# A change to a kernel

A Trainium2 kernel in Tile for eight cores. Each change is traced through the code before it is run; then its result is given, and at the end why.

## The inputs

From the reference program:

~~~python
kernel_name = 'mk_decoder_postln_d1_seqx_r4_24ba00'
~~~

The reference program's inputs, by name, type and shape, before any split over the cores:

~~~text
x: bfloat16 [8, 256, 256]
ctx_1024: bfloat16 [8, 256, 256]
L0_attn_W_kv: bfloat16 [256, 64]
L0_attn_g_kv: bfloat16 [64]
L0_attn_W_kdec: bfloat16 [64, 256]
L0_attn_W_vdec: bfloat16 [64, 256]
L0_attn_W_q: bfloat16 [256, 128]
L0_attn_W_qdec: bfloat16 [128, 256]
L0_attn_W_krope: bfloat16 [256, 512]
L0_attn_W_qrope: bfloat16 [128, 512]
L0_attn_W_o: bfloat16 [256, 256]
L0_xattn_W: bfloat16 [256, 256]
L0_xattn_b: bfloat16 [256]
L0_ffn_Wg: bfloat16 [256, 8]
L0_ffn_bg: bfloat16 [8]
L0_ffn_W1: bfloat16 [8, 256, 1024]
L0_ffn_b1: bfloat16 [8, 1024]
L0_ffn_W2: bfloat16 [8, 1024, 256]
L0_ffn_b2: bfloat16 [8, 256]
~~~

## The kernel

This version passes the check below.

~~~python
import numpy as np
import ml_dtypes
import concourse.bass as bass
import concourse.tile as tile
from concourse import mybir
from concourse.libnrt import PhysicalAddress, get_dma_mask_from_physical, logical_to_physical_core_id
BF = mybir.dt.bfloat16
F32 = mybir.dt.float32
F16 = mybir.dt.float16
I32 = mybir.dt.int32
U32 = mybir.dt.uint32
AF = mybir.ActivationFunctionType
OP = mybir.AluOpType
AX = mybir.AxisListType
ET = mybir.EngineType
CORES = ("core_a", "core_b", "hbm")
def input_shard_spec():
    return {"x": (CORES, None, None), "ctx_1024": (CORES, None, None)}
def _tables():
    inv = 1.0 / 10000.0 ** (np.arange(0, 32, 2, dtype=np.float32) / 32)
    fr = np.outer(np.arange(256, dtype=np.float32), inv)
    cos = np.cos(np.concatenate([fr, fr], -1)).T
    sin = np.sin(np.concatenate([fr, fr], -1)).T.copy()
    sin[:16] *= -1
    cos, sin = np.tile(cos, (4, 1)), np.tile(sin, (4, 1))
    rope = np.concatenate([cos, sin], 1).reshape(128, 2, 2, 128).transpose(0, 2, 1, 3).reshape(128, 512)
    return [rope.astype(ml_dtypes.bfloat16)]
def kernel(tc, ins, outs):
    nc = tc.nc
    PE, ACT, DVE, POOL, SP = nc.tensor, nc.scalar, nc.vector, nc.gpsimd, nc.sync
    ctx_ = []
    def open_(g):
        p = g.__enter__()
        ctx_.append(g)
        return p
    sb = open_(tc.sbuf_pool(name="sb", bufs=1))
    wk = open_(tc.sbuf_pool(name="wk", bufs=3))
    pb = open_(tc.psum_pool(name="pb", bufs=2))
    po = open_(tc.psum_pool(name="po", bufs=3))
    pj = open_(tc.psum_pool(name="pj", bufs=1))
    def big(dt=F32):
        return pb.tile([128, 2, 512] if dt == F32 else [128, 2, 1024], dt, tag="big", name="big")
    def small(dt=F32):
        return po.tile([128, 512] if dt == F32 else [128, 1024], dt, tag="small", name="small")
    (c_rope,) = [nc.inline_tensor(m, name="ctab%d" % i) for i, m in enumerate(_tables())]
    def load(eng, name, shape, src):
        t = sb.tile(shape, BF, name=name)
        eng.dma_start(out=t[:], in_=src)
        return t
    def kp(w):
        return ins[w].rearrange("(k p) n -> p k n", p=128)
    sched = tc.manual_schedule()
    sched.__enter__()
    ACT.preload_act_table_set("natural_log_exp_and_others")
    wz = sb.tile([128, 512], BF, name="wz")
    DVE.memset(wz[:], 0.0)
    onest = sb.tile([128, 128], BF, name="onest")
    DVE.memset(onest[:], 1.0)
    identt = sb.tile([128, 128], BF, name="identt")
    maskt = sb.tile([128, 128], BF, name="maskt")
    lowert = sb.tile([128, 128], BF, name="lowert")
    ident, lower, ones = identt[:], lowert[:], onest[:]
    POOL.affine_select(ident, ones, [[-1, 128]], OP.is_equal, 0.0, base=0, channel_multiplier=1)
    POOL.affine_select(maskt[:], wz[:, 0:128], [[1, 128]], OP.is_ge, -1e30, base=0, channel_multiplier=-1)
    x_sb = load(SP, "x_sb", [128, 2, 256], ins["x"][0].rearrange("(t p) d -> p t d", p=128))
    wkv = sb.tile([128, 2, 128], BF, name="wkv")
    DVE.memset(wkv[:], 0.0)
    SP.dma_start(out=wkv[:, :, 0:64], in_=kp("L0_attn_W_kv"))
    wq = load(SP, "wq", [128, 2, 128], kp("L0_attn_W_q"))
    wqr = load(SP, "wqr", [128, 1, 512], kp("L0_attn_W_qrope"))
    wkr = load(SP, "wkr", [128, 2, 512], kp("L0_attn_W_krope"))
    w1r = load(SP, "w1r", [8, 1024], ins["L0_ffn_W1"][:, 0, :])
    wqd = load(POOL, "wqd", [128, 256], ins["L0_attn_W_qdec"][:, :])
    wkd = load(POOL, "wkd", [64, 256], ins["L0_attn_W_kdec"][:, :])
    gkv = sb.tile([128, 1], BF, name="gkv")
    DVE.memset(gkv[:], 0.0)
    POOL.dma_start(out=gkv[0:64, :], in_=ins["L0_attn_g_kv"].rearrange("(p o) -> p o", o=1))
    wqdP = sb.tile([128, 16, 32], BF, name="wqdP")
    wkdP = sb.tile([128, 16, 32], BF, name="wkdP")
    DVE.memset(wqdP[:], 0.0)
    DVE.memset(wkdP[:], 0.0)
    POOL.tensor_copy(wqdP[:, :, 0:16], wqd[:].rearrange("p (h i) -> p h i", i=16))
    POOL.tensor_copy(wkdP[0:64, :, 0:16], wkd[:].rearrange("p (h i) -> p h i", i=16))
    xb = load(POOL, "xb", [128, 256], ins["L0_xattn_b"][:].partition_broadcast(128))
    b2 = load(POOL, "b2", [8, 256], ins["L0_ffn_b2"][:, :])
    wg = load(POOL, "wg", [128, 2, 8], kp("L0_ffn_Wg"))
    bg = load(POOL, "bg", [1, 8], ins["L0_ffn_bg"].rearrange("(o n) -> o n", o=1))
    w1n = sb.tile([8, 1024], BF, name="w1n")
    w1d = nc.dram_tensor("w1d", [8, 1024], BF)
    rope = load(SP, "rope", [128, 2, 2, 128], c_rope.rearrange("p (t c n) -> p t c n", t=2, c=2))
    wvd = sb.tile([128, 256], BF, name="wvd")
    DVE.memset(wvd[:], 0.0)
    SP.dma_start(out=wvd[0:64, :], in_=ins["L0_attn_W_vdec"][:, :])
    c_sb = load(SP, "c_sb", [128, 2, 256], ins["ctx_1024"][0].rearrange("(t p) d -> p t d", p=128))
    wo = load(SP, "wo", [128, 2, 256], kp("L0_attn_W_o"))
    xw = load(SP, "xw", [128, 2, 256], kp("L0_xattn_W"))
    pm32 = sb.tile([128, 2], F32, name="pm32")
    DVE.tensor_reduce(pm32[:], ident.rearrange("p (a b j) -> p b a j", b=2, j=16), AX.XY, OP.add)
    epsk = sb.tile([128, 1], F32, name="epsk")
    DVE.memset(epsk[:], 1e-6)
    epsl = sb.tile([128, 1], F32, name="epsl")
    DVE.memset(epsl[:], 1e-5)
    vaug = sb.tile([128, 2, 16, 17], BF, name="vaug")
    DVE.memset(vaug[:, :, :, 16:17], 1.0)
    caug = sb.tile([128, 2, 16, 17], BF, name="caug")
    DVE.memset(caug[:, :, :, 16:17], 1.0)
    w1 = sb.tile([128, 8, 2, 1024], BF, name="w1")
    w2 = sb.tile([128, 8, 8, 256], BF, name="w2")
    def load_w1(e):
        if e < 8:
            SP.dma_start(out=w1[:, e], in_=ins["L0_ffn_W1"][e].rearrange("(k p) f -> p k f", p=128))
    def load_w2(e):
        if e < 8:
            SP.dma_start(out=w2[:, e], in_=ins["L0_ffn_W2"][e].rearrange("(j p) d -> p j d", p=128))
    load_w1(0)
    load_w1(1)
    def shift_w1(e):
        POOL.dma_start(out=w1[:, e], in_=w1d[e].partition_broadcast(128).unsqueeze(1).to_broadcast([128, 2, 1024]), accum_op=OP.add)
        SP.dma_start(out=w1[0:1, e, 0], in_=ins["L0_ffn_b1"][e].rearrange("(o n) -> o n", o=1))
        load_w1(e + 4)
        load_w2(e + 2)
    def transposed(dst_of, src, evac):
        ps = small(BF)
        for k in range(2):
            PE.transpose(ps[:, k * 128:k * 128 + 128], src[:, k * 128:k * 128 + 128], ident)
        evac(dst_of, ps[:, 0:256].rearrange("p (k n) -> p k n", k=2))
    def vcopy(d, s):
        DVE.tensor_copy(d, s)
    def acopy(d, s):
        ACT.copy(d, s)
    xT = sb.tile([128, 2, 256], BF, name="xT")
    junkp = pj.tile([128, 512], F32, name="junkp")
    def fill(n, w=512):
        for _ in range(n):
            PE.matmul(junkp[:, 0:w], wz[:, 0:128], wz[:, 0:w], start=True, stop=True)
    fill(5)
    transposed(xT[:, :, 0:128], x_sb[:, 0], acopy)
    transposed(xT[:, :, 128:256], x_sb[:, 1], vcopy)
    def rot(w, k, name):
        r = sb.tile([128, k, 512], BF, name=name)
        wv = w[:].rearrange("p k (h s i) -> p (k h) s i", s=2, i=16)
        rv = r[:].rearrange("p k (h s i) -> p (k h) s i", s=2, i=16)
        DVE.tensor_copy(rv[:, :, 0, :], wv[:, :, 1, :])
        DVE.tensor_copy(rv[:, :, 1, :], wv[:, :, 0, :])
        return r
    fill(1)
    pkt = big()
    pk = pkt[:, 0, 0:256]
    for k in range(2):
        PE.matmul(pk, wkv[:, k], xT[:, k], start=(k == 0), stop=(k == 1))
    pq = small()
    for k in range(2):
        PE.matmul(pq[:, 0:256], wq[:, k], xT[:, k], start=(k == 0), stop=(k == 1))
    sq = sb.tile([128, 256], BF, name="sq")
    ACT.activation(sq[:], pk, AF.Square)
    qcT = sb.tile([128, 256], BF, name="qcT")
    wqrR = rot(wqr, 1, "wqrR")
    DVE.tensor_copy(qcT[:], pq[:, 0:256])
    wkrR = rot(wkr, 2, "wkrR")
    pm = big()
    PE.matmul(pm[:, 0, 0:256], ones, sq[:], start=True, stop=True)
    fill(1)
    lnr = sb.tile([128, 256], F32, name="lnr")
    ACT.activation(lnr[:], pm[:, 0, 0:256], AF.Ln, bias=epsk[:], scale=1.0 / 64)
    rinv = sb.tile([128, 256], F32, name="rinv")
    ACT.activation(rinv[:], lnr[:], AF.Exp, scale=-0.5)
    kvT = sb.tile([128, 256], BF, name="kvT")
    SC1 = float(1.0 / np.sqrt(48.0))
    qkR = [sb.tile([128, 4, 2, 128], BF, name="qkR%d" % t) for t in range(2)]
    qkC = [sb.tile([128, 4, 2, 128], BF, name="qkC%d" % t) for t in range(2)]
    def unit_mm(t, g):
        ts = slice(t * 128, t * 128 + 128)
        gs = slice(g * 128, g * 128 + 128)
        ps = small()
        for i in range(2):
            for k in range(2):
                PE.matmul(ps[:, i * 256 + 128:i * 256 + 256], (wkrR if i else wkr)[:, k, gs], xT[:, k, ts],
                          start=(k == 0), stop=(k == 1))
        for i in range(2):
            PE.matmul(ps[:, i * 256:i * 256 + 128], (wqrR if i else wqr)[:, 0, gs], qcT[:, ts], start=True, stop=True)
        return ps
    def unit_raw(ps):
        raw = wk.tile([128, 512], BF, name="roperaw")
        ACT.copy(raw[:], ps[:])
        return raw
    def unit_rope(t, g, raw, via_act):
        if via_act:
            raw = unit_raw(raw)
        tmp = wk.tile([128, 512], BF, name="ropetmp")
        DVE.tensor_tensor(tmp[:].rearrange("p (c a n) -> p c a n", c=2, a=2), raw[:].rearrange("p (c a n) -> p c a n", c=2, a=2),
                          rope[:, t].unsqueeze(2).to_broadcast([128, 2, 2, 128]), OP.mult)
        return lambda: DVE.tensor_tensor(qkR[t][:, g].rearrange("p a n -> p (a n)"), tmp[:, 0:256], tmp[:, 256:512], OP.add)
    def unit(t, g, via_act):
        return unit_rope(t, g, unit_mm(t, g), via_act)
    def content(t, gp):
        ts = slice(t * 128, t * 128 + 128)
        pc = small()
        for gi in range(2):
            g = 2 * gp + gi
            o = pc[:, gi * 256:gi * 256 + 256]
            PE.matmul(o[:, 0:128], wqdP[:, 4 * g:4 * g + 4, :].rearrange("p h i -> p (h i)"), qcT[:, ts], start=True, stop=True)
            PE.matmul(o[:, 128:256], wkdP[:, 4 * g:4 * g + 4, :].rearrange("p h i -> p (h i)"), kvT[:, ts], start=True, stop=True)
        ACT.copy(qkC[t][:, 2 * gp:2 * gp + 2].rearrange("p b c n -> p (b c n)"), pc[:])
    def values(t):
        pv = small()
        PE.matmul(pv[:, 0:256], kvT[:, t * 128:t * 128 + 128], wvd[:], start=True, stop=True)
        ACT.copy(vaug[:, t, :, 0:16], pv[:, 0:256].rearrange("p (h i) -> p h i", i=16))
    def self_scores(t, todo):
        w = 128 * (t + 1) * len(todo[0][1])
        tiles = [big() for _ in todo]
        for ps, (rp, gps) in zip(tiles, todo):
            nm = 128 * len(gps)
            for ri in range(2):
                PE.matmul(ps[:, ri, 0:nm], ident, maskt[:].unsqueeze(1).to_broadcast([128, len(gps), 128]), start=True, stop=False)
        gps = todo[0][1]
        for kb in range(t, -1, -1):
            for gi, g in enumerate(gps):
                c0 = (gi + len(gps) * (kb != t)) * 128
                for src, first in ((qkC, True), (qkR, False)):
                    for ps, (rp, _) in zip(tiles, todo):
                        for ri in range(2):
                            r = 32 * (2 * rp + ri)
                            PE.matmul(ps[:, ri, c0:c0 + 128], src[kb][r:r + 32, g, 1, :], src[t][r:r + 32, g, 0, :],
                                      start=first and kb != t, stop=not first and (kb != t or gi == len(gps) - 1))
        res = []
        for ps, (rp, gps) in zip(tiles, todo):
            P = wk.tile([128, 2, w], BF, name="P%d" % t, bufs=4)
            ACT.activation(P[:], ps[:, :, 0:w], AF.Exp, scale=SC1)
            res.append((rp, gps, P))
        return res
    def self_av(t, o, rp, gps, P):
        nb = t + 1
        for ri in range(2):
            for gi, g in enumerate(gps):
                h = 4 * g + 2 * rp + ri
                for kb in range(nb):
                    c0 = (gi + len(gps) * (kb != t)) * 128
                    PE.matmul(o[:, h * 17:h * 17 + 17], P[:, ri, c0:c0 + 128], vaug[:, kb, h, :], start=(kb == 0), stop=(kb == nb - 1))
    rec = sb.tile([128, 4, 16], F32, name="rec")
    x1b = sb.tile([128, 2, 256], BF, name="x1b")
    x1T = sb.tile([128, 2, 256], BF, name="x1T")
    x2b = sb.tile([128, 2, 256], BF, name="x2b")
    x2T = sb.tile([128, 2, 256], BF, name="x2T")
    def ln_stats(z):
        st = wk.tile([128, 6], F32, name="st")
        DVE.bn_stats(st[:], z)
        mv = wk.tile([128, 2], F32, name="mv")
        DVE.bn_aggr(mv[:], st[:])
        return mv
    def ln_rstd(mv):
        rs = wk.tile([128, 1], F32, name="rs")
        ACT.activation(rs[:], mv[:, 1:2], AF.Ln, bias=epsl[:], scale=1.0)
        rs2 = wk.tile([128, 1], F32, name="rs2")
        ACT.activation(rs2[:], rs[:], AF.Exp, scale=-0.5)
        return rs2
    def ln_apply(out, z, mv, rs2):
        DVE.tensor_scalar(out, z, mv[:, 0:1], rs2[:], OP.subtract, OP.mult)
    def post(t, which, o):
        w, res, dst, dstT = ((wo, x_sb, x1b, x1T), (xwT, x1b, x2b, x2T))[which]
        ov = o[:, 0:272].rearrange("p (h i) -> p h i", i=17)
        rc = rec[:, 2 * which + t, :]
        DVE.reciprocal(rc.unsqueeze(2), ov[:, :, 16:17])
        att = wk.tile([128, 256], BF, name="att")
        DVE.tensor_tensor(att[:].rearrange("p (h i) -> p h i", i=16), ov[:, :, 0:16],
                          rc.unsqueeze(2).to_broadcast([128, 16, 16]), OP.mult)
        yield
        attT = wk.tile([128, 2, 128], BF, name="attT")
        transposed(attT[:], att[:], vcopy)
        yield
        pz = small()
        PE.matmul(pz[:, 0:256], ident, res[:, t], start=True, stop=False)
        if which:
            PE.matmul(pz[:, 0:256], ident, xb[:], start=False, stop=False)
        for k in range(2):
            PE.matmul(pz[:, 0:256], attT[:, k], w[:, k], start=False, stop=(k == 1))
        mv = ln_stats(pz[:, 0:256])
        yield
        rs2 = ln_rstd(mv)
        ln_apply(dst[:, t], pz[:, 0:256], mv, rs2)
        yield
        transposed(dstT[:, :, t * 128:t * 128 + 128], dst[:, t], vcopy)
        yield
    def x_scores(t, g, rp):
        ps = big()
        for par in range(2):
            for kb in range(2):
                c0 = (par * 2 + kb) * 128
                for ri in range(2):
                    r = 32 * (2 * rp + ri)
                    PE.matmul(ps[:, ri, c0:c0 + 128], ctxM[par][r:r + 32, g, kb * 128:kb * 128 + 128],
                              x1T[r:r + 32, g, t * 128:t * 128 + 128], start=True, stop=True)
        P = wk.tile([128, 2, 512], BF, name="Px", bufs=4)
        ACT.activation(P[:], ps[:], AF.Exp, scale=0.25)
        return P
    def x_av(t, o, g, rp, P):
        for ri in range(2):
            for par in range(2):
                h = 8 * g + 2 * (2 * rp + ri) + par
                for kb in range(2):
                    c0 = (par * 2 + kb) * 128
                    PE.matmul(o[:, h * 17:h * 17 + 17], P[:, ri, c0:c0 + 128], caug[:, kb, h, :], start=(kb == 0), stop=(kb == 1))
    ctxM = [sb.tile([128, 2, 256], BF, name="ctxM%d" % i) for i in range(2)]
    xwT = sb.tile([128, 2, 256], BF, name="xwT")
    b2T = sb.tile([128, 2, 8], F32, name="b2T")
    ctxT = sb.tile([128, 2, 256], BF, name="ctxT")
    every = [sb.tile([128, 8, 256], BF, name="every%d" % t) for t in range(2)]
    def prep_ctx():
        for t in range(2):
            transposed(ctxT[:, :, t * 128:t * 128 + 128], c_sb[:, t], vcopy)
        for i in range(2):
            POOL.tensor_scalar(ctxM[i][:], ctxT[:], pm32[:, i:i + 1], None, OP.mult)
    def prep_misc():
        for t in range(2):
            transposed(xwT[:, :, t * 128:t * 128 + 128], xw[:, t], vcopy)
        pbt = small(BF)
        for k in range(2):
            PE.transpose(pbt[:, k * 8:k * 8 + 8], b2[:, k * 128:k * 128 + 128], ident[0:8, 0:8])
        DVE.tensor_copy(b2T[:], pbt[:, 0:16].rearrange("p (k e) -> p k e", k=2))
    iota5 = sb.tile([128, 512], F16, name="iota5")
    iota8 = sb.tile([128, 8], F32, name="iota8")
    mx = sb.tile([128, 2, 8], F32, name="mx")
    ix = sb.tile([128, 2, 8], U32, name="ix")
    oh = sb.tile([128, 2, 2, 2, 8], BF, name="oh")
    ohs = sb.tile([128, 2, 2, 8], BF, name="ohs")
    eg0 = sb.tile([128, 8], BF, name="eg0")
    dl = sb.tile([128, 2], F32, name="dl")
    wts = sb.tile([128, 2, 2], F32, name="wts")
    ee = sb.tile([128, 2], F32, name="ee")
    e1 = sb.tile([128, 2], F32, name="e1")
    junk = sb.tile([128, 2], F32, name="junk")
    def route(t):
        pg = small()
        for k in range(2):
            PE.matmul(pg[:, 0:8], x2T[:, k, t * 128:t * 128 + 128], wg[:, k], start=(k == 0), stop=False)
        PE.matmul(pg[:, 0:8], ones[0:1, :], bg[:], start=False, stop=True)
        DVE.max(mx[:, t], pg[:, 0:8])
        DVE.max_index(ix[:, t], mx[:, t], pg[:, 0:8])
        if t:
            DVE.tensor_tensor(dl[:], mx[:, :, 1], mx[:, :, 0], OP.subtract)
            ACT.activation(ee[:], dl[:], AF.Exp)
            ACT.activation(junk[:], ee[:], AF.Gelu)
        ixb = ix[:, t, 0:2].unsqueeze(2).to_broadcast([128, 2, 8])
        i8b = iota8[:].unsqueeze(1).to_broadcast([128, 2, 8])
        DVE.tensor_tensor(oh[:, t, 0], i8b, ixb, OP.is_equal)
        DVE.tensor_tensor(oh[:, t, 1], i8b, ixb, OP.is_gt)
    def route_sums(t):
        DVE.tensor_tensor(ohs[:, t], oh[:, t, :, 0], oh[:, t, :, 1], OP.add)
        if t == 0:
            DVE.tensor_tensor(eg0[:], ohs[:, 0, 0], ohs[:, 0, 1], OP.add)
    okc = sb.tile([128, 64], F32, name="okc")
    okd = sb.tile([128, 64], F32, name="okd")
    okb = sb.tile([128, 64], BF, name="okb")
    oki = sb.tile([1, 1], I32, name="oki")
    def softmax_check():
        rf = rec[:].rearrange("p a h -> p (a h)")
        POOL.tensor_scalar(okc[:], rf, 1e-30, None, OP.is_ge)
        POOL.tensor_scalar(okd[:], rf, 1e30, None, OP.is_le)
        POOL.tensor_tensor(okb[:], okc[:], okd[:], OP.mult)
    def softmax_flag():
        pf = small()
        PE.matmul(pf[:, 0:64], ones, okb[:], start=True, stop=True)
        DVE.tensor_reduce(oki[:], pf[0:1, 0:64], AX.X, OP.min)
    def load_flag():
        return nc.values_load(oki[0:1, 0:1], min_val=0, max_val=128,
                              skip_runtime_bounds_check_because="count of rows in range")
    def safe_attention():
        qk = sb.tile([128, 2, 2, 4, 2, 128], BF, name="sfqk")
        for t in range(2):
            DVE.tensor_copy(qk[:, 0, t], qkC[t][:])
            DVE.tensor_copy(qk[:, 1, t], qkR[t][:])
        mk = sb.tile([128, 3, 128], BF, name="sfmk")
        DVE.memset(mk[:, 0], 0.0)
        DVE.tensor_copy(mk[:, 1], maskt[:])
        DVE.memset(mk[:, 2], -1e30)
        def at(ap, i):
            return ap[:, bass.ds(i, 1)].rearrange("p a n -> p (a n)")
        mrow = sb.tile([128, 8], F32, name="sfmr")
        def head(which, t, h, o):
            n = 8 if which else 4
            scale = 0.25 if which else SC1
            g, mr = h // n, mrow[:, bass.ds(h % n, 1)]
            qm = wk.tile([128, 2, 128], BF, name="sfq", bufs=1)
            ps = big()
            if which:
                DVE.tensor_scalar(qm[:, 0], x1T[:, bass.ds(g, 1), bass.ds(t * 128, 128)].rearrange("p a n -> p (a n)"), mr, None, OP.mult)
                PE.matmul(ps[:, 0, 0:256], qm[:, 0], at(ctxT[:], g), start=True, stop=True)
            else:
                for c in range(2):
                    q = qk[:, c, bass.ds(t, 1), bass.ds(g, 1), 0, :].rearrange("p a b n -> p (a b n)")
                    DVE.tensor_scalar(qm[:, c], q, mr, None, OP.mult)
                for kb in range(2):
                    d = ps[:, 0, kb * 128:kb * 128 + 128]
                    PE.matmul(d, at(mk[:], 1 - t + kb), ident, start=True, stop=False)
                    for c in range(2):
                        PE.matmul(d, qm[:, c], at(qk[:, c, kb, :, 1, :], g), start=False, stop=(c == 1))
            m = wk.tile([128, 1], F32, name="sfm", bufs=1)
            DVE.tensor_reduce(m[:], ps[:, 0, 0:256], AX.X, OP.max)
            DVE.tensor_scalar(m[:], m[:], -scale, None, OP.mult)
            P = wk.tile([128, 256], BF, name="sfP", bufs=1)
            ACT.activation(P[:], ps[:, 0, 0:256], AF.Exp, bias=m[:], scale=scale)
            pt = big(BF)
            for kb in range(2):
                PE.transpose(pt[:, 0, kb * 128:kb * 128 + 128], P[:, kb * 128:kb * 128 + 128], ident)
            PT = wk.tile([128, 2, 128], BF, name="sfPT", bufs=1)
            DVE.tensor_copy(PT[:], pt[:, 0, 0:256].rearrange("p (k n) -> p k n", n=128))
            for kb in range(2):
                PE.matmul(o[:, bass.ds(h * 17, 17)], PT[:, kb], at((caug if which else vaug)[:, kb], h), start=(kb == 0), stop=(kb == 1))
        for which in range(2):
            w, res, dst, dstT = ((wo, x_sb, x1b, x1T), (xwT, x1b, x2b, x2T))[which]
            n = 8 if which else 4
            DVE.tensor_reduce(mrow[:, 0:n], ident.rearrange("p (r j) -> p r j", r=n), AX.X, OP.add)
            with tc.For_i(0, 2) as t:
                o = small()
                with tc.For_i(0, 16) as h:
                    head(which, t, h, o)
                ov = o[:, 0:272].rearrange("p (h i) -> p h i", i=17)
                rc = wk.tile([128, 16], F32, name="sfrc", bufs=1)
                DVE.reciprocal(rc[:].unsqueeze(2), ov[:, :, 16:17])
                att = wk.tile([128, 256], BF, name="att")
                DVE.tensor_tensor(att[:].rearrange("p (h i) -> p h i", i=16), ov[:, :, 0:16],
                                  rc[:].unsqueeze(2).to_broadcast([128, 16, 16]), OP.mult)
                attT = wk.tile([128, 2, 128], BF, name="attT")
                transposed(attT[:], att[:], vcopy)
                pz = small()
                rt = wk.tile([128, 256], BF, name="sfr", bufs=1)
                DVE.tensor_copy(rt[:], at(res[:], t))
                PE.matmul(pz[:, 0:256], ident, rt[:], start=True, stop=False)
                if which:
                    PE.matmul(pz[:, 0:256], ident, xb[:], start=False, stop=False)
                for k in range(2):
                    PE.matmul(pz[:, 0:256], attT[:, k], w[:, k], start=False, stop=(k == 1))
                mv = ln_stats(pz[:, 0:256])
                z = wk.tile([128, 256], BF, name="sfz", bufs=1)
                ln_apply(z[:], pz[:, 0:256], mv, ln_rstd(mv))
                DVE.tensor_copy(at(dst[:], t), z[:])
                transposed(dstT[:, :, bass.ds(t * 128, 128)], z[:], vcopy)
    G01, G23 = (0, 1), (2, 3)
    jobs = [(g, rp) for g in range(2) for rp in range(2)]
    P0, P1, X0, X1 = [], [], [], []
    def s0(*todo):
        P0.extend(self_scores(0, todo))
    def s1(rp, gps):
        P1.extend(self_scores(1, [(rp, gps)]))
    def xs(t, i):
        (X0, X1)[t].append(jobs[i] + (x_scores(t, *jobs[i]),))
    DVE.tensor_scalar(w1n[:], w1r[:], -1.0, None, OP.mult)
    SP.dma_start(out=w1d[:, :], in_=w1n[:])
    load_w1(2)
    load_w1(3)
    load_w2(0)
    load_w2(1)
    DVE.scalar_tensor_tensor(kvT[:], pk, gkv[:, 0:1], rinv[:], OP.mult, OP.mult)
    POOL.affine_select(lower, ones, [[1, 128]], OP.is_gt, 0.0, base=0, channel_multiplier=-1)
    POOL.iota(iota5[:], [[1, 512]], base=0, channel_multiplier=0, allow_small_or_imprecise_dtypes=True)
    POOL.iota(iota8[:], [[1, 8]], base=0, channel_multiplier=0, allow_small_or_imprecise_dtypes=True)
    a0 = unit(0, 0, False)
    a1 = unit(0, 1, True)
    a0(), a1()
    content(0, 0)
    a0 = unit(0, 2, False)
    a1 = unit(0, 3, True)
    a0(), a1()
    s0((0, G01), (1, G01))
    a0 = unit(1, 0, False)
    psu = unit_mm(1, 1)
    content(0, 1)
    a1 = unit_rope(1, 1, psu, True)
    a0(), a1()
    content(1, 0)
    s0((0, G23), (1, G23))
    values(0)
    a0 = unit(1, 2, False)
    psu = unit_mm(1, 3)
    a0()
    raw = unit_raw(psu)
    s1(0, G01)
    POOL.tensor_copy(caug[:, :, :, 0:16], c_sb[:].rearrange("p t (h i) -> p t h i", i=16))
    for t in range(2):
        POOL.memset(every[t][:, 1:8], 0.0)
    shift_w1(0)
    shift_w1(1)
    prep_ctx()
    o0 = small()
    for a in P0:
        self_av(0, o0, *a)
    content(1, 1)
    p00 = post(0, 0, o0)
    next(p00)
    unit_rope(1, 3, raw, False)()
    s1(1, G01)
    next(p00)
    s1(0, G23)
    values(1)
    next(p00)
    o1 = small()
    self_av(1, o1, *P1[0])
    next(p00)
    s1(1, G23)
    self_av(1, o1, *P1[1])
    fill(2)
    next(p00)
    self_av(1, o1, *P1[2])
    self_av(1, o1, *P1[3])
    xs(0, 0)
    p01 = post(1, 0, o1)
    next(p01)
    xs(0, 1)
    fill(2)
    next(p01)
    prep_misc()
    for e in range(2, 6):
        shift_w1(e)
    xs(0, 2)
    next(p01)
    q0 = small()
    x_av(0, q0, *X0[0])
    next(p01)
    fill(1)
    xs(0, 3)
    x_av(0, q0, *X0[1])
    fill(2)
    next(p01)
    x_av(0, q0, *X0[2])
    xs(1, 0)
    x_av(0, q0, *X0[3])
    p10 = post(0, 1, q0)
    next(p10)
    xs(1, 1)
    fill(2)
    xs(1, 2)
    next(p10)
    q1 = small()
    x_av(1, q1, *X1[0])
    fill(1)
    xs(1, 3)
    x_av(1, q1, *X1[1])
    next(p10)
    fill(1)
    x_av(1, q1, *X1[2])
    fill(1)
    x_av(1, q1, *X1[3])
    p11 = post(1, 1, q1)
    next(p11)
    softmax_check()
    next(p10)
    fill(1)
    next(p11)
    next(p10)
    next(p11)
    softmax_flag()
    route(0)
    fill(2)
    next(p11)
    route_sums(0)
    fill(3)
    safe = load_flag()
    next(p11)
    with tc.If(safe < 128, preferred_fallthrough_block=True, name="safe"):
        safe_attention()
        route(0)
        route_sums(0)
    route(1)
    route_sums(1)
    fill(3)
    x2g = sb.tile([128, 2, 128], BF, name="x2g")
    POOL.memset(x2g[:, :, 0:1], 1.0)
    POOL.tensor_copy(x2g[:, :, 1:128], x2b[:, :, 1:128])
    pr = small()
    gt1 = ohs[:, 1, 1].unsqueeze(1).to_broadcast([128, 2, 8])
    PE.matmul(pr[:, 0:16], ones, ohs[:, 0].rearrange("p a e -> p (a e)"), start=True, stop=False)
    PE.matmul(pr[:, 0:16], ones, ohs[:, 1].rearrange("p a e -> p (a e)"), start=False, stop=True)
    pos = pr[:, 16:32].rearrange("p (t e) -> p t e", t=2)
    PE.matmul(pos, ones, gt1, start=True, stop=False)
    PE.matmul(pos[:, 0], lower, ohs[:, 0, 0], start=False, stop=False)
    PE.matmul(pos[:, 0], ones, ohs[:, 0, 1], start=False, stop=False)
    PE.matmul(pos[:, 1], lower, ohs[:, 1, 0], start=False, stop=False)
    PE.matmul(pos[:, 1], ones, eg0[:], start=False, stop=True)
    fill(3)
    DVE.tensor_scalar(e1[:], ee[:], 1.0, None, OP.add)
    DVE.reciprocal(wts[:, 0], e1[:])
    DVE.tensor_tensor(wts[:, 1], wts[:, 0], ee[:], OP.mult)
    cnti = sb.tile([1, 16], I32, name="cnti")
    psel = sb.tile([128, 2, 2, 8], F32, name="psel")
    DVE.tensor_tensor(psel[:], oh[:, :, 0], pos.unsqueeze(2).to_broadcast([128, 2, 2, 8]), OP.mult)
    pp = sb.tile([128, 2, 2], F32, name="pp")
    DVE.tensor_reduce(pp[:], psel[:], AX.X, OP.add)
    DVE.tensor_scalar(cnti[:, 0:8], pr[0:1, 0:8], 1.0, None, OP.max)
    DVE.tensor_copy(cnti[:, 8:16], pr[0:1, 8:16])
    engs = [ET.PE, ET.Activation]
    _, nreg = nc.values_load_multi_w_load_instructions(
        cnti[0:1, 0:8], engines=engs, min_val=1, max_val=256,
        skip_runtime_bounds_check_because="counts of tokens per expert")
    xgs = [sb.tile([128, 768], BF, name="xgs%d" % k) for k in range(2)]
    for k in range(2):
        POOL.memset(xgs[k][:, 512:768], 0.0)
    m2 = [junkp]
    sel = []
    for t in range(2):
        for r in range(2):
            a = wk.tile([128, 512], BF, name="a0", bufs=4)
            DVE.tensor_scalar(a[:], iota5[:], pp[:, t, r:r + 1], None, OP.is_equal)
            sel.append(a)
    _, oreg = nc.values_load_multi_w_load_instructions(
        cnti[0:1, 8:16], engines=[ET.DVE, ET.Activation], min_val=0, max_val=512,
        skip_runtime_bounds_check_because="prefix sums of counts")
    pxb = big()
    for h in range(2):
        px = [pxb[:, k, 0:256] if h == 0 else small()[:, 0:256] for k in range(2)]
        for i in range(4):
            for k in range(2):
                PE.matmul(px[k], x2b[:, i // 2, 128:256] if k else x2g[:, i // 2], sel[i][:, h * 256:h * 256 + 256], start=(i == 0), stop=(i == 3))
        hs = slice(h * 256, h * 256 + 256)
        DVE.tensor_copy(xgs[0][:, hs], px[0])
        ACT.copy(xgs[1][:, hs], px[1])
    yTs = [sb.tile([128, 768], BF, name="yT%d" % k) for k in range(2)]
    hT = [sb.tile([128, 8, 256], BF, name="hT%d" % i) for i in range(2)]
    m2.append(small())
    PE.matmul(m2[1][:], wz[:, 0:128], wz[:], start=True, stop=True)
    xes = [xgs]
    for e in range(1, 8):
        xe = [sb.tile([128, 256], BF, name="xe%d_%d" % (e, k)) for k in range(2)]
        for k in range(2):
            DVE.tensor_copy(xe[k][:], xgs[k][:, bass.ds(oreg[e], 256)])
        xes.append(xe)
    def mm1(e):
        n = nreg[e]
        s0 = PE.shape_register(e)
        PE.move_shape([s0], [[(1, n)]])
        sa = ACT.shape_register(e)
        ACT.move_shape([sa], [[(1, n), (256, 4)]])
        for jh in range(2):
            ps = big()
            pv = ps[:].rearrange("p b (j n) -> p (b j) n", n=256)
            for jj in range(4):
                j = jh * 4 + jj
                for k in range(2):
                    PE.matmul(pv[:, jj, :].shape_from_register(s0), w1[:, e, k, j * 128:j * 128 + 128],
                              xes[e][k][:, 0:256].shape_from_register(s0), start=(k == 0), stop=(k == 1))
            ACT.activation(hT[e % 2][:, jh * 4:jh * 4 + 4, :].shape_from_register(sa),
                           pv.shape_from_register(sa), AF.Gelu)
    def mm2(e, act):
        s0 = PE.shape_register(e)
        ps = m2[e % 2]
        for dt in range(2):
            for j in range(8):
                PE.matmul(ps[:, dt * 256:dt * 256 + 256].shape_from_register(s0), w2[:, e, j, dt * 128:dt * 128 + 128],
                          hT[e % 2][:, j, :].shape_from_register(s0), start=(j == 0), stop=(j == 7))
        for dt in range(2):
            dst, src = yTs[dt][:, bass.ds(oreg[e], 256)], ps[:, dt * 256:dt * 256 + 256]
            if act and dt:
                ACT.activation(dst, src, AF.Identity, bias=b2T[:, dt, e:e + 1])
            else:
                DVE.tensor_scalar(dst, src, b2T[:, dt, e:e + 1], None, OP.add)
    def combine_matrix(t):
        t0 = wk.tile([128, 512], BF, name="t0")
        t1 = wk.tile([128, 512], BF, name="t1")
        eng = (POOL, DVE)[t]
        eng.tensor_scalar(t0[:], iota5[:], pp[:, t, 0:1], wts[:, 0, t:t + 1], OP.is_equal, OP.mult)
        eng.tensor_scalar(t1[:], iota5[:], pp[:, t, 1:2], wts[:, 1, t:t + 1], OP.is_equal, OP.mult)
        eng.tensor_tensor(T[:, t], t0[:], t1[:], OP.add)
    TT = sb.tile([128, 4, 256], BF, name="TT")
    for e in range(6, 8):
        shift_w1(e)
    T = sb.tile([128, 2, 512], BF, name="T")
    combine_matrix(0)
    mm1(0)
    for e in range(1, 8):
        mm1(e)
        mm2(e - 1, False)
        if e == 2:
            combine_matrix(1)
        if e == 7:
            ACT.preload_act_table_set("natural_log_exp_and_others")
        if e == 6:
            pt = small(BF)
            for s in range(4):
                for t in range(2):
                    PE.transpose(pt[:, s * 256 + t * 128:s * 256 + t * 128 + 128], T[:, t, s * 128:s * 128 + 128], ident)
            DVE.tensor_copy(TT[:], pt[:].rearrange("p (s n) -> p s n", s=4))
    mm2(7, True)
    m2.append(small())
    for _ in range(2):
        PE.matmul(m2[2][:], wz[:, 0:128], wz[:], start=True, stop=True)
    ys = sb.tile([128, 4, 256], BF, name="ys")
    py = small(BF)
    for s in range(4):
        for dt in range(2):
            PE.transpose(py[:, s * 256 + dt * 128:s * 256 + dt * 128 + 128], yTs[dt][:, s * 128:s * 128 + 128], ident)
    pzs = [small() for _ in range(2)]
    for t in range(2):
        PE.matmul(pzs[t][:, 0:256], ident, x2b[:, t], start=True, stop=False)
    DVE.tensor_copy(ys[:, 0:2], py[:, 0:512].rearrange("p (s n) -> p s n", s=2))
    ACT.copy(ys[:, 2:4], py[:, 512:1024].rearrange("p (s n) -> p s n", s=2))
    for t in range(2):
        for s in range(4):
            PE.matmul(pzs[t][:, 0:256], TT[:, s, t * 128:t * 128 + 128], ys[:, s], start=False, stop=(s == 3))
    mine = [e[:, 0] for e in every]
    mv = [None, None]
    mv[0] = ln_stats(pzs[0][:, 0:256])
    rs0 = ln_rstd(mv[0])
    mv[1] = ln_stats(pzs[1][:, 0:256])
    ln_apply(mine[0], pzs[0][:, 0:256], mv[0], rs0)
    ln_apply(mine[1], pzs[1][:, 0:256], mv[1], ln_rstd(mv[1]))
    sched.__exit__(None, None, None)
    out_t = outs[0].rearrange("b (t p) d -> t p b d", p=128)
    with tc.collective(replica_groups=[list(range(8))], shared_outs=[e[:, 1:8] for e in every], sems=8) as cc:
        recv = cc.sems
        for arm in tc.SwitchCoreId([ET.Pool, ET.SP, ET.Activation]):
            rank = arm.logical % 8
            node = arm.node_id_4
            phys = [logical_to_physical_core_id(arm.logical - rank + r, node) for r in range(8)]
            masks = [get_dma_mask_from_physical(p, phys[0]) for p in phys]
            root = PhysicalAddress.from_phys(phys[0], node_id=node)
            if rank:
                for t in range(2):
                    cc.remote_dma(every[t][:, rank], mine[t], remote_sem=recv[4 * t + rank // 2], pid=root.pnc,
                                  routing_id=root.rid, dma_engine_mask=masks[rank])
                continue
            cc.wait_entry_barrier(synchronizes=[e[:, 1:8] for e in every])
            for t in range(2):
                for p in range(4):
                    lo, hi = 2 * p, 2 * p + 2
                    cc.wait_inc(recv[4 * t + p], sum(bin(m).count("1") for m in masks[max(lo, 1):hi]),
                                acquire=[every[t][:, max(lo, 1):hi]])
                    (SP, ACT)[p // 2].dma_start(out=out_t[t][:, lo:hi], in_=every[t][:, lo:hi])
    for g in reversed(ctx_):
        g.__exit__(None, None, None)
~~~

## The check

Each version is built for the chip and then run in the instruction-level simulator with its race detector on. The run must end, and the outputs must be finite and agree with the reference within bounds. A version can fail by a data race, a semaphore race, a deadlock, NaN or inf, wrong values, a read of memory that it has not written, or a refusal by the build. The simulator fills memory that was never written with NaN and refuses most reads of bytes that still belong to an earlier tile. Tile gives a tile its slot at its first write; tiles of one tag take their slots in the order in which the code first writes them, while other ready work may be reordered; a deadlock over slots is found when the kernel is built.

## Change 1, to the kernel above

~~~diff
--- before.py
+++ after.py
@@ -638,62 +638,59 @@
                               xes[e][k][:, 0:256].shape_from_register(s0), start=(k == 0), stop=(k == 1))
             ACT.activation(hT[e % 2][:, jh * 4:jh * 4 + 4, :].shape_from_register(sa),
                            pv.shape_from_register(sa), AF.Gelu)
-    def mm2(e, act):
+    def mm2(e, last):
         s0 = PE.shape_register(e)
-        ps = m2[e % 2]
+        ps = big()[:, :, 0:256] if last else m2[e % 2][:].rearrange("p (b n) -> p b n", b=2)
         for dt in range(2):
             for j in range(8):
-                PE.matmul(ps[:, dt * 256:dt * 256 + 256].shape_from_register(s0), w2[:, e, j, dt * 128:dt * 128 + 128],
+                PE.matmul(ps[:, dt, :].shape_from_register(s0), w2[:, e, j, dt * 128:dt * 128 + 128],
                           hT[e % 2][:, j, :].shape_from_register(s0), start=(j == 0), stop=(j == 7))
         for dt in range(2):
-            dst, src = yTs[dt][:, bass.ds(oreg[e], 256)], ps[:, dt * 256:dt * 256 + 256]
-            if act and dt:
+            dst, src = yTs[dt][:, bass.ds(oreg[e], 256)], ps[:, dt, :]
+            if last and dt:
                 ACT.activation(dst, src, AF.Identity, bias=b2T[:, dt, e:e + 1])
             else:
                 DVE.tensor_scalar(dst, src, b2T[:, dt, e:e + 1], None, OP.add)
     def combine_matrix(t):
         t0 = wk.tile([128, 512], BF, name="t0")
         t1 = wk.tile([128, 512], BF, name="t1")
-        eng = (POOL, DVE)[t]
-        eng.tensor_scalar(t0[:], iota5[:], pp[:, t, 0:1], wts[:, 0, t:t + 1], OP.is_equal, OP.mult)
-        eng.tensor_scalar(t1[:], iota5[:], pp[:, t, 1:2], wts[:, 1, t:t + 1], OP.is_equal, OP.mult)
-        eng.tensor_tensor(T[:, t], t0[:], t1[:], OP.add)
+        POOL.tensor_scalar(t0[:], iota5[:], pp[:, t, 0:1], wts[:, 0, t:t + 1], OP.is_equal, OP.mult)
+        POOL.tensor_scalar(t1[:], iota5[:], pp[:, t, 1:2], wts[:, 1, t:t + 1], OP.is_equal, OP.mult)
+        POOL.tensor_tensor(T[:, t], t0[:], t1[:], OP.add)
     TT = sb.tile([128, 4, 256], BF, name="TT")
     for e in range(6, 8):
         shift_w1(e)
     T = sb.tile([128, 2, 512], BF, name="T")
-    combine_matrix(0)
+    for t in range(2):
+        combine_matrix(t)
     mm1(0)
     for e in range(1, 8):
         mm1(e)
-        mm2(e - 1, False)
-        if e == 2:
-            combine_matrix(1)
         if e == 7:
             ACT.preload_act_table_set("natural_log_exp_and_others")
-        if e == 6:
-            pt = small(BF)
-            for s in range(4):
-                for t in range(2):
-                    PE.transpose(pt[:, s * 256 + t * 128:s * 256 + t * 128 + 128], T[:, t, s * 128:s * 128 + 128], ident)
-            DVE.tensor_copy(TT[:], pt[:].rearrange("p (s n) -> p s n", s=4))
+        mm2(e - 1, False)
+    pt = small(BF)
+    for s in range(4):
+        for t in range(2):
+            PE.transpose(pt[:, s * 256 + t * 128:s * 256 + t * 128 + 128], T[:, t, s * 128:s * 128 + 128], ident)
     mm2(7, True)
-    m2.append(small())
+    DVE.tensor_copy(TT[:], pt[:].rearrange("p (s n) -> p s n", s=4))
     for _ in range(2):
-        PE.matmul(m2[2][:], wz[:, 0:128], wz[:], start=True, stop=True)
+        PE.matmul(m2[1][:], wz[:, 0:128], wz[:], start=True, stop=True)
     ys = sb.tile([128, 4, 256], BF, name="ys")
-    py = small(BF)
+    py = big(BF)
     for s in range(4):
         for dt in range(2):
-            PE.transpose(py[:, s * 256 + dt * 128:s * 256 + dt * 128 + 128], yTs[dt][:, s * 128:s * 128 + 128], ident)
+            PE.transpose(py[:, s // 2, s % 2 * 256 + dt * 128:s % 2 * 256 + dt * 128 + 128], yTs[dt][:, s * 128:s * 128 + 128], ident)
     pzs = [small() for _ in range(2)]
     for t in range(2):
         PE.matmul(pzs[t][:, 0:256], ident, x2b[:, t], start=True, stop=False)
-    DVE.tensor_copy(ys[:, 0:2], py[:, 0:512].rearrange("p (s n) -> p s n", s=2))
-    ACT.copy(ys[:, 2:4], py[:, 512:1024].rearrange("p (s n) -> p s n", s=2))
-    for t in range(2):
-        for s in range(4):
-            PE.matmul(pzs[t][:, 0:256], TT[:, s, t * 128:t * 128 + 128], ys[:, s], start=False, stop=(s == 3))
+    DVE.tensor_copy(ys[:, 0:2], py[:, 0, 0:512].rearrange("p (s n) -> p s n", s=2))
+    ACT.copy(ys[:, 2:4], py[:, 1, 0:512].rearrange("p (s n) -> p s n", s=2))
+    for s0 in range(0, 4, 2):
+        for t in range(2):
+            for s in (s0, s0 + 1):
+                PE.matmul(pzs[t][:, 0:256], TT[:, s, t * 128:t * 128 + 128], ys[:, s], start=False, stop=(s == 3))
     mine = [e[:, 0] for e in every]
     mv = [None, None]
     mv[0] = ln_stats(pzs[0][:, 0:256])
~~~

### Trace

1. The diff by hunk.
   - `mm2(e, last)`: `ps` becomes `big()[:, :, 0:256]` for the last expert, otherwise `m2[e % 2]` viewed as `p b n`. Matmul outputs and evacuation sources become `ps[:, dt, :]`.
   - `combine_matrix`: both t now run on POOL, both before `mm1(0)`. It touches `t0`, `t1`, `T`.
   - The expert loop: the activation-table preload moves ahead of `mm2(6)`. The `pt` transposes leave trip e=6 and go after the loop, and the `TT` copy goes after `mm2(7, True)`.
   - `m2.append(small())` is dropped, and the two filler matmuls write `m2[1]`.
   - `py` moves from tag small to tag big, indexed `[s // 2, s % 2 * 256 + ...]`.
   - The final accumulation goes by pairs of s.

2. PSUM space. `big` has two slots of [128,2,512] fp32, 4 KiB or two banks each, so four banks. `small` has three slots of one bank, and `junkp` takes one. The total is eight banks, and the pools are unchanged. `big(BF)` is [128,2,1024] bf16, also 4 KiB. It fits.

3. Do the small slots deadlock? First writes at the end run: `m2[1]` (before the expert loop), `pt`, `pzs[0]`, `pzs[1]`. Three slots take the first three. `pzs[1]` needs a release. `m2[1]` is last touched by the filler matmuls, which come before the `pzs` matmuls on PE; `pt` is last read by the DVE `TT` copy, which takes its data only from PE transposes already issued and follows only DVE work coded before `pzs`. Neither waits on `pzs[1]`, so the slot frees up.

4. Do the big slots deadlock? mm1(7) takes both slots, one per jh. The last `ps` takes one after the Gelu of jh=0, which is coded before it. `py` takes the slot of jh=1 after its Gelu. Both Gelus depend only on mm1's matmuls and on work coded before them. No cycle forms.

5. `py` coverage. For s=0, columns 0..255 of bank 0; s=1, 256..511 of bank 0; s=2, 0..255 of bank 1; s=3, 256..511 of bank 1. The copies read `py[:, 0, 0:512]` and `py[:, 1, 0:512]`: exactly the written bytes. DVE and ACT now read different banks, and the transposes have bf16 input and output with unit step, in even runs.

6. Final accumulation. The `ident` matmul starts each `pzs[t]` with `start=True`. The order is now t0 s0,s1; t1 s0,s1; t0 s2,s3; t1 s2,s3, with stop on s=3. The two groups sit in separate small slots, hence separate banks, so one start cannot clear the other's bits. By the Trainium skill's PSUM page a `first_mm` matmul clears only its own bank. This closes.

7. `combine_matrix` on POOL. Operands `iota5`, `pp`, `wts`, `t0`, `t1`, `T` are all SBUF tiles, legal for GpSimd, which cannot reach PSUM. t=0 already used the same instruction forms. `pp` and `wts` are written by DVE earlier in the code. `t0` has three buffers, and two are used. `T[:, 0]` and `T[:, 1]` are both written before the `pt` transposes that read them. Tile tracks the cross-engine dependence. This closes.

8. The preload moved. Trip e=7 runs mm1(7) with its Gelus first, then the preload, then `mm2(6, False)`, which uses only DVE for evacuation. `mm2(7, True)` uses Identity, which the skill's ScalarE page lists as cheap filler in every set. No Gelu follows the preload.

9. mm2 for e=0..6. `m2[0]` is `junkp`, `m2[1]` is the small tile; viewed with b=2, `ps[:, dt, :]` is columns dt*256..dt*256+255, the same as before. The matmul is narrowed by `.shape_from_register(s0)`, loaded by `PE.move_shape([s0], [[(1, n)]])`, so it writes n columns. The evacuation is not narrowed: `src` is all 256 columns. Who wrote columns n..255? For `junkp`, `fill` wrote all 512 columns with zeros. For `m2[1]`, the line `PE.matmul(m2[1][:], wz[:, 0:128], wz[:], ...)` wrote all 512. So both buffers are whole before the first wide read.

10. mm2 for e=7. `ps = big()[:, :, 0:256]` is a new tile. Who writes it? Only the sixteen matmuls `PE.matmul(ps[:, dt, :].shape_from_register(s0), ...)`, so columns 0..n-1 of each bank's first 256. There is no full-width matmul into it. The readers are `DVE.tensor_scalar(dst, src, b2T[:, dt, e:e + 1], ...)` for dt=0 and `ACT.activation(dst, src, AF.Identity, ...)` for dt=1, each with `src = ps[:, dt, :]`, 256 columns.

11. Could n be 256, closing the gap? `nreg` comes from `cnti`, the per-expert counts over 256 tokens with two choices each: 512 assignments over eight experts, 64 on average. n equals 256 only if every token on the core picks expert 7. With about 64, columns 64..255 of both banks are read without a write under this tile. All eight cores would need 256 to escape.

12. What lies in those columns? The slot belonged to mm1(7) jh=0, whose `pv` blocks were 256 wide, j=0 at bank 0 columns 0..255 and j=2 at bank 1 columns 0..255, also filled only to n. So columns n..255 hold data of still older tiles or of the mm1 tile under earlier n. The simulator refuses most reads of bytes that still belong to an earlier tile. mm1 itself avoids this: its Gelu reads `pv.shape_from_register(sa)` with n.

13. Would the numbers be wrong apart from that refusal? `dst` for e=7 starts at `oreg[7]`; with n the real count, columns past oreg+n are at 512 or above, and `py` transposes only 0..511 of `yTs`. The stale columns would not reach the output, even though they are copied. So the fault is in the read itself, not in the values.

14. Do the bank accesses collide in the new `ps`? dt=0 is in one bank read by DVE, dt=1 in the other read by ACT, both after the matmuls. The filler matmuls write `m2[1]`, last read by DVE in mm2(5), which Tile orders before the overwrite. This closes.

15. Weighing. Slots, banks, the table preload and the POOL move all close. The wide evacuation of the last expert reads a fresh PSUM tile past the n columns written, on every schedule, because the full-width initialisation exists only for `junkp` and `m2[1]`. The expected first failure is the refused read at `mm2(7, True)`; a pass would need the check not to apply to columns whose contents never matter.

Verdict before the run: it reads memory that it has not written, or goes out of bounds (chance of passing: 12 in 100).

### Result

The version read memory that it had not written, or went out of bounds.

~~~text
concourse.bass_interp.WorkerFailure: Worker process crashed during simulation: 1 (exit code 1), 2 (exit code 1), 3 (exit code 1), 4 (exit code 1), 5 (exit code 1), 6 (exit code 1), 7 (exit code 1), 8 (exit code 1)
Worker 1 raised RuntimeError: Attempt to read data for psum tensor big_1621 (id: 96) accessed memory that's potentially conflicting with
- big_803 (line 42, id: 52)
(The other workers' errors are in this exception's `raised`, and on stderr.)
~~~

## Trying a fix

Step 10 found it: `big_1621` is likely the last expert's `ps`, written only to column n and read 256 wide, while `big_803` still owns leftover bytes. The repair must write all 256 columns of both banks first, as `junkp` and `m2[1]` already have.

~~~diff
--- before.py
+++ after.py
@@ -642,4 +642,7 @@
         s0 = PE.shape_register(e)
         ps = big()[:, :, 0:256] if last else m2[e % 2][:].rearrange("p (b n) -> p b n", b=2)
+        if last:
+            for dt in range(2):
+                PE.matmul(ps[:, dt, :], wz[:, 0:128], wz[:, 0:256], start=True, stop=True)
         for dt in range(2):
             for j in range(8):
~~~

Two zero matmuls, one per bank, now own every column that the two evacuations read; each `j == 0` matmul then restarts its bank with `start=True`, so the zeros add nothing. No tile is added, so PSUM stays at eight banks and the slot order is unchanged. `pt` and `py` are fully written before they are read. The remaining risk is a fault in the moved `pt`, `py` or filler lines that this read hid, which seems small. Chance of passing: 90 in 100.

The patched version passed the check.

The run confirms that with every column of `ps` written first the check passes, and that `ps` was the tile refused; it was not run on a chip. The patch cures the read of unwritten bytes, keeps the whole change and gives up only two more matmuls. "`pt` and `py` are fully written" is false of `py`: columns 512 to 1023 of each bank stay unwritten, and unread. "The repair must write all 256 columns" is too strict: reads narrowed to n columns, as the Gelu in `mm1` is, would also take no unwritten column; that was not run.

## Why change 1 failed

The rule, from the check's text: most reads of bytes that still belong to an earlier tile are refused; this one was, even though the values are never used. Ownership goes by tile, so earlier writes to the slot do not count. Before the change, `fill` and the `wz` matmul had written `junkp` and `m2[1]` in full.

On a chip the surplus columns look harmless: expert 7's real columns end at 512 in `yTs`, since the counts total 512, and `py` transposes only 0 to 511. The stale values land past that and are never read. This objection is the checker's only; not run on a chip.

The trace in hindsight. The forecast before the first run was right. Steps 9 to 11 decided it, and they hold: full-width writers for `junkp` and `m2[1]`, none for the new `big()` tile.

Steps 2 and 5 recount correctly: eight banks, and `py` written over columns 0 to 511 of each bank, which are the ones read. The patched version leaves both as they were and passes.

Step 12 names mm1(7) jh=0 as the slot's last holder and leaves the owner of the bytes between "still older tiles" and "the mm1 tile under earlier n". mm1(7) uses the same n, so it did not write the columns past n. Which older tile the message means stays open, since it does not say which tile of the code that is.

Step 11's average of 64 is 512 over 8. The counts of the test's routing are not printed, but the refusal shows that n was below 256 on worker 1, the only one whose error is printed.

To carry over. When a register-shaped matmul is moved from a reused, fully initialised PSUM tile to a newly allocated one, check that every column a later read takes was written under the new tile, by whatever writes, or narrow the read to the columns written.
